# A change to a kernel

A Trainium2 kernel in raw Bass. Each change is traced through the code before it is run; then its result is given, and at the end why.

## The inputs

From the reference program:

~~~python
kernel_name = 'mk_adj_preln_d2_adj_r2_d24bcc'
_drawn_inputs = setup_inputs
def setup_inputs(seed: int=0):
    np.random.seed(seed)
    _w = jnp.asarray
    def _rec_inputs():
        import jax
        import jax.numpy as jnp
        _gk = jax.random.key(seed)
        x = -0.000929 + 1 * jax.random.normal(jax.random.fold_in(_gk, 1), (8192, 64), jnp.float32)
        _a = jax.random.bernoulli(jax.random.fold_in(_gk, 2), 0.000976562, (8192, 8192))
        _a = jnp.logical_or(_a, jnp.eye(8192, dtype=bool))
        _af = _a.astype(jnp.float32)
        _af = _af * jax.random.uniform(jax.random.fold_in(_gk, 3), (8192, 8192), jnp.float32, 0.05, 1)
        adj = _af
        return (x, adj)
    x, adj = _rec_inputs()
    def _L0_gnn_setup():
        import jax, jax.numpy as jnp
        import numpy as np
        P_DROP = 0.1
        key = jax.random.key(seed)
        k1, k2, k3 = jax.random.split(key, 3)
        N, D = (8192, 64)
        x = jax.random.normal(k1, (N, D), dtype=jnp.float32)
        adj = jax.random.uniform(k2, (N, N), dtype=jnp.float32)
        u = jax.random.uniform(k3, (N, D), dtype=jnp.float32)
        return {'x': x, 'adj': adj, 'u': u}
    _L0_gnn_all = _L0_gnn_setup()
    _L0_gnn_in = {k: v for k, v in _L0_gnn_all.items() if k in ('u',)}
    del _L0_gnn_all
    def _L1_gnn_setup():
        import jax, jax.numpy as jnp
        import numpy as np
        HOP = 2
        N = 8192
        HIDDEN = 64
        key = jax.random.key(seed)
        k1, k2, k3 = jax.random.split(key, 3)
        user_embs = jax.random.normal(k1, (N, HIDDEN), dtype=jnp.float32)
        adj = jax.random.uniform(k2, (N, N), dtype=jnp.float32)
        limit = float(np.sqrt(6.0 / (2 * HIDDEN + HIDDEN)))
        W = jax.random.uniform(k3, (HOP, 2 * HIDDEN, HIDDEN), dtype=jnp.float32, minval=-limit, maxval=limit)
        return {'user_embs': user_embs, 'adj': adj, 'W': W}
    _L1_gnn_all = _L1_gnn_setup()
    _L1_gnn_in = {k: v for k, v in _L1_gnn_all.items() if k in ('W',)}
    del _L1_gnn_all
    return {'x': x, 'adj': adj, 'L0_gnn_u': _L0_gnn_in['u'], 'L1_gnn_W': _L1_gnn_in['W']}
def setup_inputs(seed=0):
    import zlib
    import numpy as np
    out = dict(_drawn_inputs(seed))
    spreads = {}
    factors = {}
    for name, (base, spread) in spreads.items():
        noise = np.random.default_rng([zlib.crc32(name.encode()), seed]).standard_normal(out[name].shape)
        drawn = base * np.exp(spread * noise) if base else spread * noise
        out[name] = jnp.asarray(drawn.astype(out[name].dtype))
    for name, factor in factors.items():
        out[name] = (out[name] * factor).astype(out[name].dtype)
    return out
~~~

## The kernel

This version passes the check below. Parts that the changes do not touch are left out, as marked.

~~~python
from contextlib import ExitStack
import numpy as np
import concourse.bass as bass
from concourse import mybir
N, D = 8192, 64
P = 128
BLK = 512
NB = N // BLK
Q = BLK // P
KT = N // P
# ... lines 11 to 31 stand in the diff
            return ctx.enter_context(nc.sbuf_tensor(name, shape, dt))
        def bank(name, shape):
            return ctx.enter_context(nc.psum_tensor(name, shape, F32))
# ... lines 35 to 46 stand in the diff
        hs = sb("hs", [P, Q, D])
        h2s = sb("h2s", [P, Q, D])
        xs = sb("xs", [P, Q, D])
        xc = sb("xc", [P, Q, D])
        col = sb("col", [P, Q, D])
        ident = sb("ident", [P, P])
        eye2 = sb("eye2", [P, D])
        wa = sb("wa", [P, 2, D])
        wb = sb("wb", [D, 2, D])
        zeros = sb("zeros", [P, BLK], BF16)
        epsb = sb("epsb", [P, 1])
        st = sb("st", [P, 8, KT])
        psU = bank("psU", [P, BLK])
        psF = bank("psF", [P, BLK])
        psV = bank("psV", [P, BLK])
        psD1 = bank("psD1", [P, BLK])
        psD3 = bank("psD3", [P, BLK])
        psT = bank("psT", [D, BLK])
# ... lines 65 to 74 stand in the diff
        a_var, a_std, a_x1, a_h1 = sem("a_var"), sem("a_std"), sem("a_x1"), sem("a_h1")
        b_hs, b_d1, b_T, b_hT, b_catlo, b_done, b_up, b_cat, b_fout = [sem(n) for n in (
            "b_hs", "b_d1", "b_T", "b_hT", "b_catlo", "b_done", "b_up", "b_cat", "b_fout")]
        b_z, b_h2s, b_h2, b_d3, b_d3out = [sem(n) for n in ("b_z", "b_h2s", "b_h2", "b_d3", "b_d3out")]
        b_col, b_under, b_added = sem("b_col"), sem("b_under"), sem("b_added")
        e_hs, e_T, e_hT, e_mm, e_cat, e_z, e_th, e_o, e_out = [sem(n) for n in (
            "e_hs", "e_T", "e_hT", "e_mm", "e_cat", "e_z", "e_th", "e_o", "e_out")]
        block = ctx.enter_context(nc.Block())
        def settle(eng):
# ... lines 84 to 119 stand in the diff
            with sp.Fori(1, NB) as i:
                for s in range(NB):
                    sp.wait_ge(slot_free[s % SLOTS], USES * i + s // SLOTS)
                    sp.dma_start(slot(s), adj[i * NB + s]).then_inc(slot_full[s % SLOTS], 16)
            def load(k, use, block):
                sp.wait_ge(slot_free[k], use)
                settle(sp)
                sp.dma_start(ring[:, k, :], block()).then_inc(slot_full[k], 16)
# ... lines 128 to 148 stand in the diff
                    with sp.If(b % 2 == 0):
# ... lines 150 to 168 stand in the diff
                nc.tensor.matmul(ps[:, :], zeros[:, 0:P], zeros[:, :], start=True, stop=False, skip_group_check=True)
            def one(ps, moving, h, start=False):
                for q in range(Q):
                    lo = D * (q % 2)
                    m = nc.tensor.matmul(ps[lo:lo + D, :], h(q), moving[:, q * BLK:(q + 1) * BLK],
                                         start=start and q < 2, stop=q >= Q - 2, skip_group_check=True)
                return m
            def two(ps, moving, h):
                for q in range(Q):
                    m = nc.tensor.matmul(ps[:, :], h(q), moving[:, q * BLK:(q + 1) * BLK],
                                         start=False, stop=q == Q - 1, skip_group_check=True)
                return m
            def left(j):
                return lambda q: H[:, Q * j + q, 0:D]
            def both(j):
                return lambda q: H[:, Q * j + q, :]
            def first_layer_rows():
                for q in range(Q):
                    c = slice(q * P, (q + 1) * P)
                    nc.tensor.matmul(psZ[:, q * D:(q + 1) * D], cat[:, c], eye2[:, :], start=True, stop=False)
                    m = nc.tensor.matmul(psZ[:, q * D:(q + 1) * D], fus[0:D, c], eye2[0:D, :], start=False, stop=True)
                m.then_inc(a_xp, 1)
            def transposes(src):
                for q in range(Q):
                    m = nc.tensor.transpose(psT[:, q * P:(q + 1) * P], src[:, q, :], ident[:, :])
                return m
            def weights(hop, cat=cat, hT=hT[:, 0, :]):
                for q in range(Q):
                    c = slice(q * P, (q + 1) * P)
                    nc.tensor.matmul(psZ[:, q * D:(q + 1) * D], cat[:, c], wa[:, hop, :], start=True, stop=False)
# ... lines 199 to 205 stand in the diff
                    pe.wait_ge(a_f_out, i)
                open_bank(psU)
# ... lines 208 to 215 stand in the diff
                        continue
                    if s == 0:
                        first_layer_rows()
                    pe.wait_ge(slot_full[s % SLOTS], 16 * (USES * i + s // SLOTS + 1))
                    with pe.If(i < s + 1):
                        one(psU, slot(s), left(s)).then_inc(slot_free[s % SLOTS], 1)
                    with pe.Else():
                        pe.wait_ge(a_h1, s + 1)
                        two(psF, slot(s), both(s)).then_inc(slot_free[s % SLOTS], 1)
# ... lines 225 to 230 stand in the diff
            pe.wait_ge(a_f_out, NB)
            first_layer_rows()
            fixed = lambda h: lambda q: h[:, q, :]
            def row_b(t, a=None, b=None):
                pe.wait_ge(b_fout, t + 1)
                open_bank(psF)
# ... lines 237 to 275 stand in the diff
                            pe.wait_ge(b_d3out, t)
                            pe.wait_ge(b_h2, t + 1)
                        with pe.If(b % 2 == 0):
                            one(ps, diag[:, 1 - last, :], fixed(h), start=True).then_inc(there, 1)
                        with pe.Else():
                            one(ps, diag[:, last, :], fixed(h), start=True).then_inc(there, 1)
                pe.wait_ge(b_cat, t + 1)
# ... lines 283 to 298 stand in the diff
                        pe.wait_ge(b_h2, NB + 1)
                    for q in range(Q):
                        lo = D * (q % 2)
                        x = nc.tensor.matmul(ps[lo:lo + D, :], left(1 - j)(q), ring[:, m, q * BLK:(q + 1) * BLK],
                                             start=j == 0 and q < 2, stop=j == 1 and q >= 2, skip_group_check=True)
                    x.then_inc(slot_free[m], 1)
                nc.tensor.matmul(ps[:, 0:1], zeros[:, 0:P], zeros[:, 0:1], start=False, stop=True,
                                 skip_group_check=True).then_inc(e_mm, 1)
            def turn_tail(r):
                pe.wait_ge(e_hT, r + 1)
                pe.wait_ge(e_hs, r + 1)
                settle(pe)
                transposes(hs).then_inc(e_T, 1)
            def out_tail(r, k):
                pe.wait_ge(e_cat, r + 3)
                pe.wait_ge(e_hT, r + 2)
                pe.wait_ge(e_th, r + 1)
# ... lines 316 to 337 stand in the diff
            out_tail(13, 1)
            turn_tail(15)
            out_tail(14, 0)
            out_tail(15, 1)
        @block.scalar
        def _(act):
            act.dma_start(ident[:, :], eye).then_inc(consts, 16)
            act.dma_start(eye2[0:D, :], eye[0:D, 0:D]).then_inc(consts, 16)
            act.dma_start(eye2[D:P, :], eye[0:D, 0:D]).then_inc(consts, 16)
# ... lines 347 to 355 stand in the diff
                nc.scalar.activation(cat[:, :], psU[:, :], ACT.Copy).then_inc(a_u_out, 1)
                act.wait_ge(a_var, i + 1)
                nc.scalar.activation(st[:, 2, 0:Q], st[:, 1, 0:Q], ACT.Sqrt, bias=epsb[:, 0:1],
                                     scale=1.0 / D).then_inc(a_std, 1)
            act.wait_ge(a_xp, NB)
            def row_b(t):
                act.wait_ge(b_T, t + 1)
                nc.scalar.activation(hT[:, 0, :], psT[:, :], ACT.Copy).then_inc(b_hT, 1)
                act.wait_ge(b_d1, t + 1)
                nc.scalar.activation(cat[0:D, :], psD1[0:D, :], ACT.Copy).then_inc(b_catlo, 1)
                act.wait_ge(b_h2, t + 1)
                act.wait_ge(b_d3, t + 1)
                act.wait_ge(b_z, t + 1)
                nc.scalar.activation(h2s[:, :, :], psZ[:, :].rearrange("p (q d) -> p q d", d=D),
                                     ACT.Tanh).then_inc(b_h2s, 1)
            with act.Fori(0, NB) as t:
                row_b(t)
# ... lines 373 to 380 left out
            act.sem_inc(e_hT, 1)
            act.sem_inc(e_th, 1)
            turn_tail(0, 0)
            with act.Fori(0, 7) as c:
                for k in range(1, 3):
                    r = 2 * c + k
                    turn_tail(r, k)
                    out_tail(r - 1)
            turn_tail(15, 1)
            out_tail(14)
            out_tail(15)
        @block.vector
        def _(dve):
            count = [0]
            def link(ins, base=0):
# ... lines 396 to 402 stand in the diff
                link(nc.vector.tensor_scalar(m, sum_, 1.0 / D, None, ALU.mult), base)
                link(nc.vector.tensor_tensor(xc, xin, wide(m), ALU.subtract), base)
                link(nc.vector.tensor_tensor(sq_, xc, xc, ALU.mult), base)
                nc.vector.tensor_reduce(var, sq_, AX.X, ALU.add).then_inc(var_sem, 1)
                dve.wait_ge(std_sem, var_value)
                link(nc.vector.reciprocal(r, std), base)
                link(nc.vector.tensor_scalar(m, var, 1.0 / D, EPS, ALU.mult, ALU.add), base)
                link(nc.vector.tensor_tensor(e, r, r, ALU.mult), base)
                link(nc.vector.tensor_tensor(e, e, m, ALU.mult), base)
                link(nc.vector.tensor_scalar(e, e, -0.5, 1.5, ALU.mult, ALU.add), base)
                link(nc.vector.tensor_tensor(r, r, e, ALU.mult), base)
                return nc.vector.scalar_tensor_tensor(h_out, xc, 0.0, wide(r), ALU.max, ALU.mult)
# ... lines 415 to 432 stand in the diff
                count[0] = 0
                base = base0 + per_row * i
                dve.wait_ge(a_done, i + 1)
                dve.wait_ge(a_part, i + 1)
                nc.vector.tensor_copy(fus, psF[:, :]).then_inc(a_f_out, 1)
                dve.wait_ge(a_xp, i + 1)
# ... lines 439 to 445 stand in the diff
            base0 += per_row * NB
            dve.wait_ge(a_h1, NB)
            dve.wait_ge(a_part, NB + 1)
            dve.sem_inc(b_fout, 1)
            dve.sem_inc(b_h2, 1)
            dve.sem_inc(b_added, 2)
            high = cat[D:P, :].unsqueeze(1)
            def end_row_b(t, first=False):
                own = bass.ds(NB - 1 - t, 1)
                dve.wait_ge(b_done, t + 1)
                settle(dve)
                nc.vector.tensor_tensor(high, psF[D:P, :].unsqueeze(1), part[D:P, own, :], ALU.add).then_inc(b_up, 1)
                nc.vector.tensor_copy(part[0:D, own, :], psF[0:D, :].unsqueeze(1)).then_inc(b_fout, 1)
                dve.wait_ge(b_up, t + 1)
                dve.wait_ge(b_d1, t + 1)
                nc.vector.tensor_tensor(high, psD1[D:P, :].unsqueeze(1), high, ALU.add).then_inc(b_cat, 1)
                if first:
                    dve.sem_inc(b_d3out, 1)
                else:
                    dve.wait_ge(b_d3, t + 1)
                    dve.wait_ge(b_fout, t + 1)
                    settle(dve)
                    before = bass.ds(NB - t, 1)
                    lo = part[0:D, before, :]
                    nc.vector.tensor_tensor(lo, psD3[0:D, :].unsqueeze(1), lo, ALU.add)
                    nc.vector.tensor_copy(part[D:P, before, :], psD3[D:P, :].unsqueeze(1)).then_inc(b_d3out, 1)
# ... lines 472 to 497 stand in the diff
                nc.vector.tensor_tensor(cat2[:, k % 2, :].unsqueeze(1), (psU, psV)[k % 2][:, :].unsqueeze(1),
                                        part[:, bass.ds(NB - 1 - r, 1), :], ALU.add).then_inc(e_cat, 1)
            def out_tail(r):
                dve.wait_ge(e_th, r + 2)
                settle(dve)
                rows = X[:, bass.ds(Q * (NB - 1) - Q * r, Q), :]
                nc.vector.tensor_tensor(rows, xs[:, :, :], rows, ALU.add).then_inc(e_o, 1)
            sum_tail(0, 0)
            dve.wait_ge(b_d3, NB + 1)
            nc.vector.tensor_tensor(part[0:D, 0, :], psD3[0:D, :], part[0:D, 0, :], ALU.add)
            nc.vector.tensor_copy(part[D:P, 0, :], psD3[D:P, :]).then_inc(b_d3out, 1)
            with dve.Fori(0, 7) as c:
                for k in range(1, 3):
                    r = 2 * c + k
                    sum_tail(r, k)
                    out_tail(r - 1)
            dve.wait_ge(b_d3out, NB + 1)
            dve.wait_ge(e_z, 14)
            nc.vector.tensor_copy(cat2[:, 1, :], part[:, 0, :]).then_inc(e_cat, 1)
            out_tail(14)
            out_tail(15)
        @block.gpsimd
        def _(pool):
            pool.sem_inc(a_part, 1)
            with pool.Fori(0, NB) as i:
                pool.wait_ge(a_f_out, i + 1)
                settle(pool)
                nc.gpsimd.tensor_copy(part[D:P, bass.ds(i, 1), :], fus[D:P, :].unsqueeze(1)).then_inc(a_part, 1)
# ... lines 526 to 551 stand in the diff
                pool.wait_ge(e_o, r + 2)
                settle(pool)
                pool.dma_start(out[NB - 1 - r], X[:, bass.ds(Q * (NB - 1) - Q * r, Q), :]
                               .rearrange("p q d -> p (q d)")).then_inc(e_out, 16)
            pool.wait_ge(b_d1, NB)
            nc.gpsimd.tensor_copy(hs[:, :, :], H[:, Q * (NB - 1):, 0:D]).then_inc(e_hs, 1)
            pool.wait_ge(b_h2, NB + 1)
            with pool.Fori(1, NB) as r:
                pool.wait_ge(e_T, r + 1)
                settle(pool)
                h2_of(r)
                store(r - 1)
            pool.wait_ge(e_o, NB + 1)
            pool.dma_start(out[0], X[:, 0:Q, :].rearrange("p q d -> p (q d)")).then_inc(e_out, 16)
            pool.wait_ge(e_out, 16 * NB)
def kernel(x, adj, L0_gnn_u, L1_gnn_W):
    import concourse.bacc as bacc
    from concourse.bass_utils import run_bass_kernel_spmd
    def tiles(a):
        return np.ascontiguousarray(np.asarray(a).reshape(KT, P, D).transpose(1, 0, 2)).reshape(P, KT * D)
    blocks = np.asarray(adj).reshape(NB, BLK, NB, Q, P).transpose(0, 2, 4, 3, 1)
    arrays = {
        "adj": np.ascontiguousarray(blocks).reshape(NB * NB, P, Q * BLK),
        "x": tiles(x),
        "u": tiles(L0_gnn_u),
        "w": np.ascontiguousarray(L1_gnn_W),
        "eye": np.eye(P, dtype=np.float32),
    }
    nc = bacc.Bacc("TRN2", target_bir_lowering=False, num_devices=1)
    ins = {k: nc.dram_tensor(f"{k}_dram", a.shape, F32, kind="ExternalInput").ap() for k, a in arrays.items()}
    out = nc.dram_tensor("out_dram", (NB, P, Q * D), F32, kind="ExternalOutput").ap()
    gnn_program(nc, ins["adj"], ins["x"], ins["u"], ins["w"], ins["eye"], out)
    r = run_bass_kernel_spmd(nc, [{f"{k}_dram": a for k, a in arrays.items()}], core_ids=[0])
    got = r.results[0]["out_dram"]
    return np.asarray(got).reshape(NB, P, Q, D).transpose(0, 2, 1, 3).reshape(N, D)
~~~

## The check

Each version is built for the chip and then run in the instruction-level simulator with its race detector on. The run must end, and the outputs must be finite and agree with the reference within bounds. A version can fail by a data race, a semaphore race, a deadlock, NaN or inf, wrong values, a read of memory that it has not written, or a refusal by the build. The simulator fills memory that was never written with NaN and refuses most reads of bytes that still belong to an earlier tile.

## Change 1, to the kernel above

~~~diff
--- before.py
+++ after.py
@@ -11,21 +11,43 @@
 SLOTS = 8
 USES = NB // SLOTS
 ITEMS = SLOTS // 2
-SETS = NB // ITEMS
+SETS = range(1, NB // ITEMS)
+SHORT = range(1, ITEMS + 1)
+PIECES = [1, 3, 4, 4, 4]
 EPS = 1e-5
 P_DROP = 0.1
-PRE = 4
-PT = KT // PRE
 F32 = mybir.dt.float32
 BF16 = mybir.dt.bfloat16
 ALU = mybir.AluOpType
 ACT = mybir.ActivationFunctionType
 AX = mybir.AxisListType
 def rows_in(a):
-    return ITEMS if a < SETS - 1 else ITEMS - 1
+    return ITEMS if a < SETS[-1] else ITEMS - 1
 def fours_before(a):
-    return sum(rows_in(c) * (c + 1) for c in range(a))
-ALL_FOURS = fours_before(SETS)
+    return sum(rows_in(c) * (c + 1) for c in SETS if c < a)
+def short_row(t):
+    place = sum(2 * r - 2 if r > 2 else r for r in SHORT if r < t)
+    number = sum(r - 2 for r in SHORT if 2 < r < t)
+    for s in range(t):
+        yield False, s, 0, place, None
+        place += 1
+        if s < t - 2:
+            yield True, s, 0, place, number
+            place += 1
+            number += 1
+SHORT_BLOCKS = 1 + max(x[3] for t in SHORT for x in short_row(t))
+SHORT_UNDER = 1 + max(x[4] for t in SHORT for x in short_row(t) if x[0])
+def long_row(a):
+    for q in range(a + 1):
+        for k in range(ITEMS):
+            place = SHORT_BLOCKS + SLOTS * (fours_before(a) + q) + 2 * k
+            yield False, ITEMS * q + k, max(0, k - ITEMS * (a - q)), place, None
+            yield (True, ITEMS * q + k, max(0, k + 2 - ITEMS * (a - q)), place + 1,
+                   SHORT_UNDER + ITEMS * (fours_before(a) + q) + k)
+B_BLOCKS = SHORT_BLOCKS + SLOTS * fours_before(SETS[-1] + 1)
+B_UNDER = SHORT_UNDER + ITEMS * fours_before(SETS[-1] + 1)
+def diag_buffer(t):
+    return 2 + t if t < 2 else t % 2
 def gnn_program(nc, adj, x, u, w, eye, out):
     with ExitStack() as ctx:
         def sb(name, shape, dt=F32):
@@ -35,12 +57,13 @@
         def sem(name):
             return ctx.enter_context(nc.semaphore(name))
         ring = sb("ring", [P, SLOTS, Q * BLK])
-        diag = sb("diag", [P, 2, Q * BLK])
+        diag = sb("diag", [P, 4, Q * BLK])
         H = sb("H", [P, KT, 2 * D])
         X = sb("X", [P, KT, D])
         part = sb("part", [P, NB + 1, BLK])
-        U_ = sb("U_", [P, PT * D])
-        sq = sb("sq", [P, PT * D])
+        per = BLK // D
+        U_ = part[:, 0:KT // per, :].rearrange("p i (t d) -> p (i t) d", d=D)
+        scratch = part[:, KT // per:KT // per + 2, :].rearrange("p i (t d) -> p (i t) d", d=D)
         cat2 = sb("cat2", [P, 2, BLK])
         cat, fus = cat2[:, 0, :], cat2[:, 1, :]
         hT = sb("hT", [D, 2, BLK])
@@ -65,10 +88,11 @@
         psZ = bank("psZ", [P, Q * D])
         slot_full = [sem(f"slot_full{k}") for k in range(SLOTS)]
         slot_free = [sem(f"slot_free{k}") for k in range(SLOTS)]
+        diag_first = [sem(f"diag_first{t}") for t in range(ITEMS)]
         diag_full, consts = sem("diag_full"), sem("consts")
-        x_in = [sem(f"x_in{k}") for k in range(PRE)]
-        u_in = [sem(f"u_in{k}") for k in range(PRE)]
-        u_used, h0_ready, pre_var, pre_std = sem("u_used"), sem("h0_ready"), sem("pre_var"), sem("pre_std")
+        x_in = [sem(f"x_in{k}") for k in range(len(PIECES))]
+        u_in = [sem(f"u_in{k}") for k in range(len(PIECES))]
+        h0_ready, pre_var, pre_std = sem("h0_ready"), sem("pre_var"), sem("pre_std")
         zero_ready = sem("zero_ready")
         dchain, settled = sem("dchain"), sem("settled")
         a_done, a_u_out, a_f_out, a_part, a_xp = [sem(n) for n in ("a_done", "a_u_out", "a_f_out", "a_part", "a_xp")]
@@ -84,36 +108,31 @@
             eng.sem_inc(settled, 1)
         def slot(s):
             return ring[:, s % SLOTS, :]
-        def upper(eng, b, a, q, k, then, otherwise):
-            if q < a or k == 0:
-                return then()
-            with eng.If(b > k - 1):
+        def among(eng, b, a, least, then, otherwise):
+            if least == 0:
                 then()
-            with eng.Else():
+            elif least >= rows_in(a):
                 otherwise()
-        def under(eng, b, a, q, k, then, otherwise):
-            least = k + 2 - ITEMS * (a - q)
-            if least <= 0:
-                return then()
-            if least >= rows_in(a):
-                return otherwise()
-            with eng.If(b > least - 1):
-                then()
-            with eng.Else():
-                otherwise()
-        def fours(a, b):
-            return fours_before(a) + (a + 1) * b
+            else:
+                with eng.If(b > least - 1):
+                    then()
+                with eng.Else():
+                    otherwise()
+        def slot_use(place, a=None, b=None):
+            use = USES * NB + place // SLOTS
+            return place % SLOTS, use if a is None else use + (a + 1) * b
+        def number_of(number, a=None, b=None):
+            return number if a is None else number + ITEMS * (a + 1) * b
         @block.sync
         def _(sp):
-            for k in range(PRE):
-                sp.dma_start(X[:, k * PT:(k + 1) * PT, :],
-                             x[:, k * PT * D:(k + 1) * PT * D]).then_inc(x_in[k], 16)
-                if k >= 1:
-                    sp.wait_ge(u_used, k)
-                sp.dma_start(U_[:, :], u[:, k * PT * D:(k + 1) * PT * D]).then_inc(u_in[k], 16)
-                if k == 0:
-                    for s in range(SLOTS):
-                        sp.dma_start(slot(s), adj[s]).then_inc(slot_full[s], 16)
+            last = 0
+            for k, blocks in enumerate(PIECES):
+                lo, hi = Q * last, Q * (last + blocks)
+                sp.dma_start(X[:, lo:hi, :], x[:, lo * D:hi * D]).then_inc(x_in[k], 16)
+                sp.dma_start(U_[:, lo:hi, :], u[:, lo * D:hi * D]).then_inc(u_in[k], 16)
+                for s in range(last, min(last + blocks, SLOTS)):
+                    sp.dma_start(slot(s), adj[s]).then_inc(slot_full[s], 16)
+                last += blocks
             for s in range(SLOTS, NB):
                 sp.wait_ge(slot_free[s % SLOTS], s // SLOTS)
                 sp.dma_start(slot(s), adj[s]).then_inc(slot_full[s % SLOTS], 16)
@@ -128,21 +147,26 @@
             def skip(k, use):
                 sp.wait_ge(slot_free[k], use)
                 sp.sem_inc(slot_full[k], 16)
-            sp.dma_start(diag[:, 0, :], adj[NB * NB - 1]).then_inc(diag_full, 16)
-            for a in range(SETS):
+            sp.dma_start(diag[:, diag_buffer(0), :], adj[NB * NB - 1]).then_inc(diag_first[0], 16)
+            for t in SHORT:
+                for is_under, s, _, place, _ in short_row(t):
+                    m, use = slot_use(place)
+                    block_at = NB * (NB - 1 - s) + NB + 1 - t if is_under else NB * (NB - 1 - t) + NB - 1 - s
+                    sp.wait_ge(slot_free[m], use)
+                    sp.dma_start(ring[:, m, :], adj[block_at]).then_inc(slot_full[m], 16)
+                if t >= ITEMS:
+                    sp.wait_ge(b_d3, t)
+                sp.dma_start(diag[:, diag_buffer(t), :], adj[(NB + 1) * (NB - 1 - t)]).then_inc(
+                    diag_first[t] if t < ITEMS else diag_full, 16)
+            for a in SETS:
                 with sp.Fori(0, rows_in(a)) as b:
-                    for q in range(a + 1):
-                        use = USES * NB + fours(a, b) + q
-                        for k in range(ITEMS):
-                            s = ITEMS * q + k
-                            upper(sp, b, a, q, k,
-                                  lambda: load(2 * k, use, lambda: adj[NB * NB - 1 - s - NB * (ITEMS * a + 1) - NB * b]),
-                                  lambda: skip(2 * k, use))
-                            under(sp, b, a, q, k,
-                                  lambda: load(2 * k + 1, use, lambda: adj[nc.s_assert_within(
-                                      NB * (NB - 1 - s) + NB - ITEMS * a - b, 0, NB * NB - 1,
-                                      skip_runtime_bounds_check_because="only rows with b > 0 get here where a is 0")]),
-                                  lambda: skip(2 * k + 1, use))
+                    for is_under, s, least, place, _ in long_row(a):
+                        m, use = slot_use(place, a, b)
+                        among(sp, b, a, least,
+                              lambda: load(m, use, lambda: adj[
+                                  NB * (NB - 1 - s) + NB - ITEMS * a - b if is_under else
+                                  NB * NB - 1 - s - NB * (ITEMS * a + 1) - NB * b]),
+                              lambda: skip(m, use))
                     sp.wait_ge(b_d3, ITEMS * a + 1 + b)
                     settle(sp)
                     where = NB * NB - 1 - (NB + 1) * (ITEMS * a + 1) - (NB + 1) * b
@@ -150,19 +174,20 @@
                         sp.dma_start(diag[:, 1, :], adj[where]).then_inc(diag_full, 16)
                     with sp.Else():
                         sp.dma_start(diag[:, 0, :], adj[where]).then_inc(diag_full, 16)
-            def load_tail(r, j, use, row):
-                load((2 * r + j) % SLOTS, use, lambda: adj[NB * row + 1 - j])
-            base = USES * NB + ALL_FOURS
+            def load_tail(r, j, c, row):
+                m, use = slot_use(B_BLOCKS + 2 * r + j)
+                load(m, use + c, lambda: adj[NB * row + 1 - j])
             for j in range(2):
-                load_tail(0, j, base, NB - 1)
+                load_tail(0, j, 0, NB - 1)
             with sp.Fori(0, 3) as c:
-                for k in range(ITEMS):
+                for k in range(1, 1 + ITEMS):
                     for j in range(2):
-                        load_tail(1 + k, j, base + (1 + k) // ITEMS + c, NB - 2 - k - ITEMS * c)
+                        load_tail(k, j, c, NB - 1 - k - ITEMS * c)
             for j in range(2):
-                load_tail(13, j, base + 3, 2)
-            sp.wait_ge(slot_free[4], base + 3)
-            sp.dma_start(ring[:, 4, :], adj[NB]).then_inc(slot_full[4], 16)
+                load_tail(13, j, 0, 2)
+            m, use = slot_use(B_BLOCKS + 28)
+            sp.wait_ge(slot_free[m], use)
+            sp.dma_start(ring[:, m, :], adj[NB]).then_inc(slot_full[m], 16)
         @block.tensor
         def _(pe):
             def open_bank(ps):
@@ -199,7 +224,6 @@
                     m = nc.tensor.matmul(psZ[:, q * D:(q + 1) * D], hT[:, c], wb[:, hop, :], start=False, stop=True)
                 return m
             pe.wait_ge(zero_ready, 1)
-            pe.wait_ge(consts, 16 * 6)
             def row_a(i, first):
                 if not first:
                     pe.wait_ge(a_u_out, i)
@@ -208,8 +232,7 @@
                 open_bank(psF)
                 for s in range(NB):
                     if first:
-                        if s % (NB // PRE) == 0:
-                            pe.wait_ge(h0_ready, s // (NB // PRE) + 1)
+                        pe.wait_ge(h0_ready, 1 + sum(s >= sum(PIECES[:k + 1]) for k in range(len(PIECES))))
                         pe.wait_ge(slot_full[s % SLOTS], 16 * (s // SLOTS + 1))
                         m = one(psU, slot(s), left(s))
                         m.then_inc(slot_free[s % SLOTS], 1)
@@ -225,6 +248,7 @@
                 nc.tensor.matmul(psU[:, 0:1], zeros[:, 0:P], zeros[:, 0:1], start=False, stop=True,
                                  skip_group_check=True).then_inc(a_done, 1)
             row_a(0, True)
+            pe.wait_ge(consts, 16 * 6)
             with pe.Fori(1, NB) as i:
                 row_a(i, False)
             pe.wait_ge(a_u_out, NB)
@@ -237,39 +261,51 @@
                 pe.wait_ge(b_hs, t + 1)
                 settle(pe)
                 transposes(hs).then_inc(b_T, 1)
-                for q in range(0 if a is None else a + 1):
-                    use = USES * NB + fours(a, b) + q
-                    for k in range(ITEMS):
-                        s = ITEMS * q + k
-                        item = ITEMS * (fours(a, b) + q) + k
-                        def pass_slot(m):
-                            pe.wait_ge(slot_full[m], 16 * use + 16)
-                            pe.sem_inc(slot_free[m], 1)
-                        def right():
-                            pe.wait_ge(slot_full[2 * k], 16 * use + 16)
-                            pe.wait_ge(b_h2, s + 2)
-                            two(psF, ring[:, 2 * k, :], both(NB - 1 - s)).then_inc(slot_free[2 * k], 1)
-                        def below():
-                            if k == 0:
-                                pe.wait_ge(b_col, t)
-                            pe.wait_ge(slot_full[2 * k + 1], 16 * use + 16)
-                            pe.wait_ge(b_added, item + 1)
-                            m = one((psU, psV)[k % 2], ring[:, 2 * k + 1, :], fixed(col), start=True)
-                            m.then_inc(slot_free[2 * k + 1], 1)
-                            nc.tensor.matmul((psU, psV)[k % 2][:, 0:1], zeros[:, 0:P], zeros[:, 0:1], start=False, stop=True,
-                                             skip_group_check=True).then_inc(b_under, 1)
-                        def none_below():
-                            pe.wait_ge(b_added, item + 2)
-                            pe.sem_inc(b_under, 1)
-                            pass_slot(2 * k + 1)
-                        upper(pe, b, a, q, k, right, lambda: pass_slot(2 * k))
-                        under(pe, b, a, q, k, below, none_below)
+                rows = long_row(a) if a else short_row(t) if t else ()
+                seen = False
+                for is_under, s, least, place, number in rows:
+                    m, use = slot_use(place, a, b)
+                    full = 16 * use + 16
+                    def right():
+                        pe.wait_ge(slot_full[m], full)
+                        pe.wait_ge(b_h2, s + 2)
+                        two(psF, ring[:, m, :], both(NB - 1 - s)).then_inc(slot_free[m], 1)
+                    def below():
+                        if not seen:
+                            pe.wait_ge(b_col, t - 2)
+                        pe.wait_ge(slot_full[m], full)
+                        pe.wait_ge(b_added, nth + 1)
+                        ps = (psU, psV)[number % 2]
+                        one(ps, ring[:, m, :], fixed(col), start=True).then_inc(slot_free[m], 1)
+                        nc.tensor.matmul(ps[:, 0:1], zeros[:, 0:P], zeros[:, 0:1], start=False, stop=True,
+                                         skip_group_check=True).then_inc(b_under, 1)
+                    def none_below():
+                        pe.wait_ge(b_added, nth + 2)
+                        pe.sem_inc(b_under, 1)
+                        pass_slot()
+                    def pass_slot():
+                        pe.wait_ge(slot_full[m], full)
+                        pe.sem_inc(slot_free[m], 1)
+                    if is_under:
+                        nth = number_of(number, a, b)
+                        among(pe, b, a, least, below, none_below)
+                        seen = seen or least == 0
+                    else:
+                        among(pe, b, a, least, right, pass_slot)
                 nc.tensor.matmul(psF[:, 0:1], zeros[:, 0:P], zeros[:, 0:1], start=False, stop=True,
                                  skip_group_check=True).then_inc(b_done, 1)
-                pe.wait_ge(diag_full, 16 * t + 16)
+                if a is None and t < ITEMS:
+                    pe.wait_ge(diag_first[t], 16)
+                else:
+                    pe.wait_ge(diag_full, 16 * (t - ITEMS) + 16)
                 if a is None:
-                    one(psD1, diag[:, 0, :], fixed(hs), start=True).then_inc(b_d1, 1)
-                    pe.sem_inc(b_d3, 1)
+                    one(psD1, diag[:, diag_buffer(t), :], fixed(hs), start=True).then_inc(b_d1, 1)
+                    if t == 0:
+                        pe.sem_inc(b_d3, 1)
+                    else:
+                        pe.wait_ge(b_d3out, t)
+                        pe.wait_ge(b_h2, t + 1)
+                        one(psD3, diag[:, diag_buffer(t - 1), :], fixed(h2s), start=True).then_inc(b_d3, 1)
                 else:
                     for last, (ps, h, there) in enumerate(((psD1, hs, b_d1), (psD3, h2s, b_d3))):
                         if last:
@@ -283,16 +319,16 @@
                 pe.wait_ge(b_catlo, t + 1)
                 pe.wait_ge(b_hT, t + 1)
                 weights(0).then_inc(b_z, 1)
-            row_b(0)
-            for a in range(SETS):
+            for t in (0, *SHORT):
+                row_b(t)
+            for a in SETS:
                 with pe.Fori(0, rows_in(a)) as b:
                     row_b(b + ITEMS * a + 1, a, b)
-            base = USES * NB + ALL_FOURS
-            def row_tail(r, k, use):
+            def row_tail(r, k, c):
                 ps = (psU, psV)[k % 2]
                 for j in range(2):
-                    m = (2 * k + j) % SLOTS
-                    pe.wait_ge(slot_full[m], 16 * use + 16)
+                    m, use = slot_use(B_BLOCKS + 2 * k + j)
+                    pe.wait_ge(slot_full[m], 16 * (use + c) + 16)
                     if j == 0:
                         pe.wait_ge(e_cat, r + 1)
                     else:
@@ -316,22 +352,23 @@
                 settle(pe)
                 weights(1, cat2[:, k % 2, :], hT[:, k % 2, :]).then_inc(e_z, 1)
             pe.sem_inc(e_T, 1)
-            row_tail(0, 0, base)
+            row_tail(0, 0, 0)
             turn_tail(0)
             pe.wait_ge(b_d3out, NB)
             one(psD3, diag[:, (NB - 1) % 2, :], fixed(h2s), start=True).then_inc(b_d3, 1)
             with pe.Fori(0, 3) as c:
                 for k in range(1, 1 + ITEMS):
                     r = ITEMS * c + k
-                    row_tail(r, k, c + base + k // ITEMS)
+                    row_tail(r, k, c)
                     turn_tail(r)
                     out_tail(r - 1, k - 1)
-            row_tail(13, 1, base + 3)
+            row_tail(13, 1, 3)
             turn_tail(13)
             out_tail(12, 0)
-            pe.wait_ge(slot_full[4], 16 * (base + 4))
+            m, use = slot_use(B_BLOCKS + 2 * 14)
+            pe.wait_ge(slot_full[m], 16 * use + 16)
             pe.wait_ge(e_cat, 14 + 1)
-            one(psU, ring[:, 4, :], left(0), start=True).then_inc(slot_free[4], 1)
+            one(psU, ring[:, m, :], left(0), start=True).then_inc(slot_free[m], 1)
             nc.tensor.matmul(psU[:, 0:1], zeros[:, 0:P], zeros[:, 0:1], start=False, stop=True,
                              skip_group_check=True).then_inc(e_mm, 1)
             turn_tail(14)
@@ -347,9 +384,12 @@
             act.dma_start(wa[0:D, :, :], w[:, 0:D, :].rearrange("k r c -> r k c")).then_inc(consts, 16)
             act.dma_start(wa[D:P, :, :], w[:, 0:D, :].rearrange("k r c -> r k c")).then_inc(consts, 16)
             act.dma_start(wb[:, :, :], w[:, D:2 * D, :].rearrange("k r c -> r k c")).then_inc(consts, 16)
-            for k in range(PRE):
+            last = 0
+            for k, blocks in enumerate(PIECES):
+                lo, hi = Q * last, Q * (last + blocks)
+                last += blocks
                 act.wait_ge(pre_var, k + 1)
-                nc.scalar.activation(st[:, 2, k * PT:(k + 1) * PT], st[:, 1, k * PT:(k + 1) * PT],
+                nc.scalar.activation(st[:, 2, lo:hi], st[:, 1, lo:hi],
                                      ACT.Sqrt, bias=epsb[:, 0:1], scale=1.0 / D).then_inc(pre_std, 1)
             with act.Fori(0, NB) as i:
                 act.wait_ge(a_done, i + 1)
@@ -396,7 +436,7 @@
                 count[0] += 1
                 ins.then_inc(dchain, 1)
                 dve.wait_ge(dchain, base + count[0])
-            def norm(xin, xc, sq_, n, k0, base, var_sem, var_value, std_sem, h_out, last_sem):
+            def norm(xin, xc, sq_, n, k0, base, var_sem, var_value, std_sem, h_out):
                 sum_, var, std, r, e, m = (st[:, j, k0:k0 + n] for j in range(6))
                 wide = lambda a: a.unsqueeze(2).broadcast_to((P, n, D))
                 link(nc.vector.tensor_reduce(sum_, xin, AX.X, ALU.add), base)
@@ -415,18 +455,18 @@
             nc.vector.memset(zeros[:, :], 0.0).then_inc(zero_ready, 1)
             link(nc.vector.memset(epsb[:, :], EPS))
             link(nc.vector.memset(st[:, :, :], 0.0))
-            for k in range(PRE):
-                a, b = k * PT, (k + 1) * PT
-                u3 = U_[:, :].rearrange("p (t d) -> p t d", d=D)
-                s3 = sq[:, :].rearrange("p (t d) -> p t d", d=D)
+            last = 0
+            for k, blocks in enumerate(PIECES):
+                lo, hi = Q * last, Q * (last + blocks)
+                last += blocks
+                h0, s3 = H[:, lo:hi, 0:D], scratch[:, 0:hi - lo, :]
                 dve.wait_ge(x_in[k], 16)
-                link(norm(X[:, a:b, :], H[:, a:b, 0:D], s3, PT, a, 0, pre_var, k + 1, pre_std, H[:, a:b, 0:D], None))
+                link(norm(X[:, lo:hi, :], h0, s3, hi - lo, lo, 0, pre_var, k + 1, pre_std, h0))
                 dve.wait_ge(u_in[k], 16)
-                link(nc.vector.tensor_scalar(s3, u3, float(np.float32(P_DROP)), float(np.float32(1.0) / np.float32(1.0 - P_DROP)),
-                                             ALU.is_ge, ALU.mult))
-                dve.sem_inc(u_used, 1)
-                nc.vector.tensor_tensor(H[:, a:b, 0:D], H[:, a:b, 0:D], s3, ALU.mult).then_inc(h0_ready, 1)
-            dve.wait_ge(h0_ready, PRE)
+                link(nc.vector.tensor_scalar(s3, U_[:, lo:hi, :], float(np.float32(P_DROP)),
+                                             float(np.float32(1.0) / np.float32(1.0 - P_DROP)), ALU.is_ge, ALU.mult))
+                nc.vector.tensor_tensor(h0, h0, s3, ALU.mult).then_inc(h0_ready, 1)
+            dve.wait_ge(h0_ready, len(PIECES))
             base0 = count[0]
             per_row = 12
             with dve.Fori(0, NB) as i:
@@ -439,7 +479,7 @@
                 rows = X[:, bass.ds(Q * i, Q), :]
                 link(nc.vector.tensor_tensor(xs[:, :, :], psZ[:, :].rearrange("p (q d) -> p q d", d=D), rows, ALU.add), base)
                 link(norm(xs[:, :, :], xc[:, :, :], h2s[:, :, :], Q, 0, base, a_var, i + 1, a_std,
-                          H[:, bass.ds(Q * i, Q), D:2 * D], None), base)
+                          H[:, bass.ds(Q * i, Q), D:2 * D]), base)
                 settle(dve)
                 nc.vector.tensor_copy(rows, xs[:, :, :]).then_inc(a_h1, 1)
                 assert count[0] == per_row
@@ -472,26 +512,32 @@
                 dve.wait_ge(b_h2s, t + 1)
                 settle(dve)
                 nc.vector.tensor_copy(H[:, bass.ds(Q * (NB - 1) - Q * t, Q), 0:D], h2s[:, :, :]).then_inc(b_h2, 1)
+            def sums(t, a=None, b=None):
+                for is_under, s, least, _, number in long_row(a) if a else short_row(t):
+                    if not is_under:
+                        continue
+                    nth = number_of(number, a, b)
+                    def add():
+                        dve.wait_ge(b_under, nth + 1)
+                        dve.wait_ge(b_added, nth + 1)
+                        nc.vector.tensor_tensor(part[:, NB - 1 - s, :], (psU, psV)[number % 2][:, :],
+                                                part[:, NB - 1 - s, :], ALU.add).then_inc(b_added, 1)
+                    def no_add():
+                        dve.wait_ge(b_under, nth + 1)
+                        dve.sem_inc(b_added, 1)
+                    among(dve, b, a, least, add, no_add)
             end_row_b(0, True)
-            for a in range(SETS):
+            for t in SHORT:
+                sums(t)
+                end_row_b(t)
+            for a in SETS:
                 with dve.Fori(0, rows_in(a)) as b:
-                    for q in range(a + 1):
-                        for k in range(ITEMS):
-                            s = ITEMS * q + k
-                            item = ITEMS * (fours(a, b) + q) + k
-                            def add():
-                                dve.wait_ge(b_under, item + 1)
-                                dve.wait_ge(b_added, item + 1)
-                                nc.vector.tensor_tensor(part[:, NB - 1 - s, :], (psU, psV)[k % 2][:, :],
-                                                        part[:, NB - 1 - s, :], ALU.add).then_inc(b_added, 1)
-                            def no_add():
-                                dve.wait_ge(b_under, item + 1)
-                                dve.sem_inc(b_added, 1)
-                            under(dve, b, a, q, k, add, no_add)
-                    end_row_b(b + ITEMS * a + 1)
+                    t = b + ITEMS * a + 1
+                    sums(t, a, b)
+                    end_row_b(t)
             dve.sem_inc(e_cat, 2)
             dve.sem_inc(e_o, 1)
-            dve.wait_ge(b_added, 2 + ITEMS * ALL_FOURS)
+            dve.wait_ge(b_added, 2 + B_UNDER)
             def sum_tail(r, k):
                 dve.wait_ge(e_mm, r + 1)
                 settle(dve)
@@ -526,26 +572,22 @@
             pool.wait_ge(a_part, NB + 1)
             pool.wait_ge(a_h1, NB)
             nc.gpsimd.tensor_copy(hs[:, :, :], H[:, Q * (NB - 1):, D:2 * D]).then_inc(b_hs, 1)
-            def h2_of_column(a, b):
-                first = nc.s_assert_within(Q * (NB - ITEMS * a) - Q * b, 0, Q * (NB - 1),
-                                           skip_runtime_bounds_check_because="only rows with b > 1 get here where a is 0")
-                pool.wait_ge(b_under, ITEMS * fours(a, b))
-                pool.wait_ge(b_h2, b + ITEMS * a + 1)
+            def row_b(t, seen):
+                pool.wait_ge(b_d1, t)
                 settle(pool)
-                nc.gpsimd.tensor_copy(col[:, :, :], H[:, bass.ds(first, Q), 0:D]).then_inc(b_col, 1)
-            for a in range(SETS):
+                nc.gpsimd.tensor_copy(hs[:, :, :], H[:, bass.ds(Q * (NB - 1) - Q * t, Q), D:2 * D]).then_inc(b_hs, 1)
+                if seen is None:
+                    return
+                if not isinstance(seen, int) or seen > 0:
+                    pool.wait_ge(b_under, seen)
+                pool.wait_ge(b_h2, t)
+                settle(pool)
+                nc.gpsimd.tensor_copy(col[:, :, :], H[:, bass.ds(Q * (NB + 1) - Q * t, Q), 0:D]).then_inc(b_col, 1)
+            for t in SHORT:
+                row_b(t, next((number for is_under, _, _, _, number in short_row(t) if is_under), None))
+            for a in SETS:
                 with pool.Fori(0, rows_in(a)) as b:
-                    t = b + ITEMS * a + 1
-                    pool.wait_ge(b_d1, t)
-                    settle(pool)
-                    nc.gpsimd.tensor_copy(hs[:, :, :], H[:, bass.ds(Q * (NB - 1) - Q * t, Q), D:2 * D]).then_inc(b_hs, 1)
-                    if a:
-                        h2_of_column(a, b)
-                    else:
-                        with pool.If(b > 1):
-                            h2_of_column(a, b)
-                        with pool.Else():
-                            pool.sem_inc(b_col, 1)
+                    row_b(b + ITEMS * a + 1, number_of(SHORT_UNDER + ITEMS * fours_before(a), a, b))
             def h2_of(r):
                 nc.gpsimd.tensor_copy(hs[:, :, :], H[:, bass.ds(Q * (NB - 1) - Q * r, Q), 0:D]).then_inc(e_hs, 1)
             def store(r):
~~~

### Trace

1. Hunks in order.
- Constants: `SETS = range(1, 4)`, `SHORT = range(1, 5)`, `PIECES`, generators `short_row` and `long_row`, totals `B_BLOCKS` and `B_UNDER`, `diag_buffer`.
- Buffers: `diag` grows from 2 to 4 blocks; `U_` and `scratch` become views of `part`; `sq` goes.
- Semaphores: `diag_first[4]` added, `x_in`/`u_in` become 5 each, `u_used` removed.
- Helpers: `among`, `slot_use`, `number_of`.
- sync: piecewise loads; rows 1 to 4 static; tail slots renumbered.
- tensor: `consts` wait moved; `h0_ready` by pieces; `row_b` by generator; short rows run psD3; tail renumbered.
- scalar: piece bounds. vector: piece bounds, `sums`. gpsimd: `row_b(t, seen)`.

2. Space, in bytes per partition. ring 65536, diag 32768, H 32768, X 16384, part 17·2048 = 34816, cat2 4096, hT 4096, five 1024 tiles 5120, ident 512, eye2 256, wa and wb 1024, zeros 1024, epsb 4, st 2048. The sum is 200452, against about 208 KiB = 212992 usable by the Trainium skill's SBUF page. It fits with over 12 KB spare.

3. Aliases. `per` = 8, so `U_` is part rows 0–7 (64 tiles) and `scratch` rows 8–9 (16 tiles); the largest piece is 4·4 = 16 tiles. They do not overlap. Could gpsimd write `part[D:P, i]` while u is still needed? It waits `a_f_out`, which follows `a_done`, which follows tensor's `h0_ready` waits up to 5, and vector itself has `dve.wait_ge(h0_ready, len(PIECES))`. Every U_ read and scratch access therefore precedes it. The removed `u_used` wait guarded a reused U_ buffer; each piece now has its own bytes.

4. Pieces. Block bounds are 0,1,4,8,12,16. Ring loads: piece 0 gives s=0, piece 1 gives 1–3, piece 2 gives 4–7, the rest are empty. Tensor's wait: s=0 → 1, s=1 → 2, s=4 → 3, s=8 → 4, s=12 → 5. Each covers the H block read by `left(s)`. `norm` lost one parameter and both calls drop one argument. Scratch reuse follows vector queue order, and linked instructions of the next `norm` come before its scratch write.

5. `consts` moved after `row_a(0, True)`. Does row 0 read a constant? It skips `first_layer_rows`, and `open_bank` reads only `zeros`, covered by `zero_ready`. The first eye2 read is in the loop, after the wait.

6. Numbering. Row 1: place 0. Row 2: places 1–2. Row 3 starts at 3: right 0, under 0, right 1, right 2, to place 6. Row 4 starts at 7: four right and two under, to 12. SHORT_BLOCKS = 13; under numbers are 0 and then 1,2, so SHORT_UNDER = 3. `fours_before` gives 0, 8, 20, and 32 at a=4. B_BLOCKS = 13+256 = 269, B_UNDER = 131. Each trip adds 8(a+1) places, so a slot is fixed and its use rises by a+1. Place 0 needs `slot_free` 32, phase A's exact total; place 8 (slot 0) needs 33. Load or skip and matmul or `pass_slot` each count once in the same generator order, so counts agree.

7. Conditions. t = 4a+1+b, right needs s < t, so b ≥ s−4a; under needs s < t−2, so b ≥ s−4a+2. Both equal the printed `least`. Last set: rows_in = 3; right s=15 has least 3, otherwise; s=14 has least 2. Addresses: right at a=3, b=2, s=14 is 255−14−208−32 = 1; under at most 252. Row 3 under is adj[254], row 15, column 14, matching col of row t−2 = 1.

8. Diagonals. Buffers for t=0..5: 2,3,0,1,0,1. Diag 4 overwrites diag 2, last read by row 3's psD3; `sp.wait_ge(b_d3, t)` with 4 is met only after that row. Row 5 goes to buffer 1 after b_d3 ≥ 5, when row 4 has read diag 3. In a=1, b=0 tensor uses buffer 1 for psD1 and 0 for psD3, matching. `diag_full`: t=4 waits 16, t=5 waits 32. The loads waiting on b_d3 wait for earlier rows only, so no cycle appears.

9. psD3 in short rows. Row 1 waits `b_d3out` 1 (vector's `sem_inc` at row 0) and `b_h2` 2 (row 0's H copy). Scalar overwrites h2s only after b_d3 ≥ t+1. After row t, b_d3 = t+1, as `end_row_b` expects.

10. col. Tensor at t=3 waits b_col 1; gpsimd increments once per row from t=3. It waits b_h2 ≥ 3, meaning rows 0 and 1. At t=4 it waits b_under ≥ 1, so the previous col read is finished. At a=1 it waits 3+8b, all earlier numbers. In long rows the first under has least 0, so the col wait is unconditional and precedes the conditional ones.

11. Banks and sums. Number n uses bank n%2 and waits b_added ≥ n+1; with the initial 2 this proves n−2 added. A trip adds an even count, so parity holds. Could number 1 (row 4, s=0) read `part[:, 15]` before number 0 (row 3, s=0) has landed? Its own b_added wait of 2 is met initially, so that line does not order them. Between them stands `end_row_b(3)`: the `high` write increments b_up, and vector waits b_up ≥ 4. The Trainium skill gives the VectorE queue as strict FIFO, so that later instruction's completion places number 0's write before the next read.

12. Are part's halves ready at t=3, s=0? Lower was written at row 0, then altered with upper at row 1 before b_d3out reaches 2; row 2's psD3 waits that, and vector waits b_d3 ≥ 3 at row 2. Ordered.

13. Skips. `none_below` waits b_added ≥ nth+2, so all earlier additions have completed before its increment; vector's `sem_inc` follows b_under. No ambiguous increment remains. The final item, number 130, is such a skip, so psU and psV are free before `row_tail(0)`; vector's 2+131 matches.

14. Tail. Row 0 takes places 269 and 270, slots 5 and 6. Loop r = 4c+k uses place 269+2k+j plus c uses on both engines. Row 13: 269+26+j against 269+2+j plus 3 uses, equal. Row 14 is 297 on both. Rows loaded are 15−r, down to 3, then 2, then adj[16].

15. Rest: closures are called immediately, and `seen`, `nth`, `pass_slot` exist before use. Scalar lines 373–380 are omitted and untouched. The riskiest access is the close reuse of `part[:, 15]` by numbers 0 and 1, closed by `dve.wait_ge(b_up, t + 1)`. No fault was found, so the forecast is that it passes.

Verdict before the run: it passes the check (chance of passing: 86 in 100).

### Result

The version passed the check.

## Why change 1 passed

A near version failed with a semaphore race:

~~~text
SemaphoreRace: PE (I-1733) waits for semaphore $116 diag_full >= 16, which can be met by SP (I-225) (incremented it to 16) and also by SP (I-242) (incremented it to 64): on hardware the wait may pass after either.
~~~

From that version to this one:

~~~diff
--- before.py
+++ after.py
@@ -89,4 +89,5 @@
         slot_full = [sem(f"slot_full{k}") for k in range(SLOTS)]
         slot_free = [sem(f"slot_free{k}") for k in range(SLOTS)]
+        diag_first = [sem(f"diag_first{t}") for t in range(ITEMS)]
         diag_full, consts = sem("diag_full"), sem("consts")
         x_in = [sem(f"x_in{k}") for k in range(len(PIECES))]
@@ -147,5 +148,5 @@
                 sp.wait_ge(slot_free[k], use)
                 sp.sem_inc(slot_full[k], 16)
-            sp.dma_start(diag[:, diag_buffer(0), :], adj[NB * NB - 1]).then_inc(diag_full, 16)
+            sp.dma_start(diag[:, diag_buffer(0), :], adj[NB * NB - 1]).then_inc(diag_first[0], 16)
             for t in SHORT:
                 for is_under, s, _, place, _ in short_row(t):
@@ -156,5 +157,6 @@
                 if t >= ITEMS:
                     sp.wait_ge(b_d3, t)
-                sp.dma_start(diag[:, diag_buffer(t), :], adj[(NB + 1) * (NB - 1 - t)]).then_inc(diag_full, 16)
+                sp.dma_start(diag[:, diag_buffer(t), :], adj[(NB + 1) * (NB - 1 - t)]).then_inc(
+                    diag_first[t] if t < ITEMS else diag_full, 16)
             for a in SETS:
                 with sp.Fori(0, rows_in(a)) as b:
@@ -293,5 +295,8 @@
                 nc.tensor.matmul(psF[:, 0:1], zeros[:, 0:P], zeros[:, 0:1], start=False, stop=True,
                                  skip_group_check=True).then_inc(b_done, 1)
-                pe.wait_ge(diag_full, 16 * t + 16)
+                if a is None and t < ITEMS:
+                    pe.wait_ge(diag_first[t], 16)
+                else:
+                    pe.wait_ge(diag_full, 16 * (t - ITEMS) + 16)
                 if a is None:
                     one(psD1, diag[:, diag_buffer(t), :], fixed(hs), start=True).then_inc(b_d1, 1)
~~~

The place most easily broken is the diagonal load. With four `diag` buffers, the loads for rows 0 to 3 are issued with no wait on an earlier diagonal: `sp.wait_ge(b_d3, t)` stands under `if t >= ITEMS`, and row 4 is the first place whose ring slot (place 8) needs a row-1 release.

In the near version all four raised `diag_full` by 16 and tensor waited `16 * t + 16`. The message says `diag_full >= 16` can be met by SP I-225 (to 16) and also by SP I-242 (to 64), likely the loads of rows 0 and 3. The rule, from the Trainium skill's DMA page: completion is not FIFO per issuing engine, and loads in flight on one semaphore fill each other's count, so each that is waited for separately needs its own.

Here `diag_first[t] if t < ITEMS else diag_full` gives each of the four its own semaphore, waited at 16. From row 4 on, sharing is safe. Row 5's load waits `b_d3` at 5, which row 4 raises only after its `diag_full` wait of 16; later rows repeat this. The kernel before the change was protected the same way: every load after the first waited `b_d3`.

On a chip. No chip run of this version is shown, and a pass in the simulator leaves that open.

The trace in hindsight. Step 8 came nearest the deciding place: its buffers, `b_d3` waits and `diag_full` values (16 for row 4, 32 for row 5) recount correctly. It never asked whether several diagonal loads in flight could meet one another's wait, so the purpose of `diag_first` went unstated. Step 15 named the reuse of `part[:, 15]` as the riskiest access, while the near run points to the diagonal semaphores. The space sum (200452), places (13, 269), unders (131) and tail slots recount as written. The pass agrees with the orderings in steps 10 to 13 in the simulator. Scalar lines 373–380 were left out and not relied on.

To carry over. When a change adds buffers so that several DMAs can be in flight at once, check whether they share one completion semaphore. If so, each needs its own, or a wait that holds back the next load until the previous one has landed or been waited for, or every wait must count all of them.
